# A change to a kernel

A Trainium2 kernel in Tile for eight cores. Each change is traced through the code before it is run; then its result is given, and at the end why.

## The inputs

From the reference program:

~~~python
kernel_name = 'mk_conv_seq_d1_conv_nhwc512_a6ee92'
_drawn_inputs = setup_float32
def setup_float32(seed: int = 0):
    np.random.seed(seed)
    _w = jnp.asarray
    def _rec_inputs():
        import jax
        import jax.numpy as jnp
        _gk = jax.random.key(0)
        x = 7.22e-05 + 1 * jax.random.normal(jax.random.fold_in(_gk, 1), (16, 32, 32, 512), jnp.float32)
        return x
    x = _rec_inputs()
    def _L0_conv_setup():
        import jax, jax.numpy as jnp
        import numpy as np
        N_HEADS = 8
        D_HEAD = 64
        SCALE = D_HEAD ** (-0.5)
        key = jax.random.key(0)
        k1, k2, k3 = jax.random.split(key, 3)
        B, H, W, C = (16, 32, 32, 512)
        ft = jax.random.normal(k1, (B, H, W, C), dtype=jnp.float32)
        w_qkv = jax.random.normal(k2, (C, N_HEADS * D_HEAD * 3), dtype=jnp.float32) * C ** (-0.5)
        b_qkv = jnp.zeros((N_HEADS * D_HEAD * 3,), dtype=jnp.float32)
        w_out = jax.random.normal(k3, (N_HEADS * D_HEAD, C), dtype=jnp.float32) * (N_HEADS * D_HEAD) ** (-0.5)
        b_out = jnp.zeros((C,), dtype=jnp.float32)
        return {'ft': ft, 'w_qkv': w_qkv, 'b_qkv': b_qkv, 'w_out': w_out, 'b_out': b_out}
    _L0_conv_all = _L0_conv_setup()
    _L0_conv_in = {k: v for k, v in _L0_conv_all.items() if k in ('w_qkv', 'b_qkv', 'w_out', 'b_out', )}
    del _L0_conv_all
    return {
        "x": x,
        "L0_conv_w_qkv": _L0_conv_in["w_qkv"],
        "L0_conv_b_qkv": _L0_conv_in["b_qkv"],
        "L0_conv_w_out": _L0_conv_in["w_out"],
        "L0_conv_b_out": _L0_conv_in["b_out"],
    }
def setup_float32(seed=0):
    import zlib
    import numpy as np
    out = dict(_drawn_inputs(seed))
    spreads = {'L0_conv_b_qkv': (0.0, 0.1), 'L0_conv_b_out': (0.0, 0.1)}
    factors = {}
    for name, (base, spread) in spreads.items():
        noise = np.random.default_rng([zlib.crc32(name.encode()), seed]).standard_normal(out[name].shape)
        drawn = base * np.exp(spread * noise) if base else spread * noise
        out[name] = jnp.asarray(drawn.astype(out[name].dtype))
    for name, factor in factors.items():
        out[name] = (out[name] * factor).astype(out[name].dtype)
    return out
def setup_inputs():
    return {k: jnp.asarray(v).astype(jnp.bfloat16) for k, v in setup_float32(0).items()}
~~~

## The kernel

This version passes the check below.

~~~python
from concourse import mybir
from concourse.libnrt import PhysicalAddress, get_dma_mask_from_physical, logical_to_physical_core_id
from concourse.masks import make_identity
BF = mybir.dt.bfloat16
F32 = mybir.dt.float32
ALU = mybir.AluOpType
ACTF = mybir.ActivationFunctionType
ET = mybir.EngineType
NB = 2
NH = 8
NP = 4
D = 64
SCALE = D ** -0.5
RMIN, RMAX = 1e-30, 1e25
def input_shard_spec():
    return {"x": (("core_a", "core_b", "hbm"), None, None, None)}
def kernel(tc, ins, outs):
    nc = tc.nc
    x = ins["x"]
    wqkv, bqkv = ins["L0_conv_w_qkv"], ins["L0_conv_b_qkv"]
    wout, bout = ins["L0_conv_w_out"], ins["L0_conv_b_out"]
    out = outs[0]
    xv = x[:, :, :, :].rearrange("b h w c -> (b h w) c").rearrange("(t p) c -> p t c", p=128)
    ov = out[:, :, :, :].rearrange("b h w c -> (b h w) c").rearrange("(r t p) c -> r t p c", r=8, p=128)
    stages = [(2 * s, 2) for s in range(7)] + [(14, 1), (15, 1)]
    stage_of = {t0 + n - 1: s for s, (t0, n) in enumerate(stages)}
    wv = wqkv[:, :].rearrange("(cc p) n -> p cc n", p=128)
    wov = wout[:, :].rearrange("(cc p) n -> p cc n", p=128)
    HALF = (slice(0, 64), slice(64, 128))
    land2 = nc.dram_tensor("reland", [7, 16, 128, 512], BF)
    land = [nc.dram_tensor(f"land{s}", [7, n, 128, 512], BF) for s, (t0, n) in enumerate(stages)]
    with tc.sbuf_pool(name="const", bufs=1) as cst, tc.sbuf_pool(name="work", bufs=2) as wk, \
            tc.psum_pool(name="psum", bufs=2) as ps, \
            tc.collective(replica_groups=[list(range(8))],
                          shared_outs=[t[:, :, :, :] for t in land] + [land2[:, :, :, :], (flags := cst.tile([128, 8, 16], BF, name="flags"))[:]],
                          sems=len(stages) + 2) as coll:
        mm = nc.tensor.matmul
        xs = [[cst.tile([128, 4, 512], BF, name=f"x{b}{h}") for h in range(2)] for b in range(NB)]
        w = [cst.tile([128, 4, 384], BF, name=f"w{p}") for p in range(NP)]
        wo = cst.tile([128, 4, 512], BF, name="wo")
        brow4 = cst.tile([4, 384], BF, name="brow4")
        brow = cst.tile([4, 2, 128], BF, name="brow")
        bvrow = cst.tile([1, 8, 64], BF, name="bvrow")
        borow = cst.tile([1, 512], BF, name="borow")
        ident = cst.tile([128, 128], BF, name="ident")
        make_identity(nc, ident[:])
        def loadw(eng, p):
            eng.dma_start(out=w[p][:], in_=wv[:, :, 384 * p:384 * p + 384])
        for t2 in range(2):
            nc.sync.dma_start(out=xs[0][0][:, 2 * t2:2 * t2 + 2, :], in_=xv[:, 2 * t2:2 * t2 + 2, :])
        loadw(nc.scalar, 0)
        nc.scalar.dma_start(out=brow4[:], in_=bqkv[:].rearrange("(p n) -> p n", p=NP))
        nc.scalar.dma_start(out=bvrow[:], in_=bqkv[:].rearrange("(o h t d) -> t o h d", o=1, h=8, t=3)[2])
        nc.scalar.dma_start(out=borow[:], in_=bout[:].rearrange("(o n) -> o n", o=1))
        nc.sync.dma_start(out=xs[0][1][:], in_=xv[:, 4:8, :])
        for p in range(1, NP):
            loadw(nc.sync, p)
        for h in range(2):
            nc.sync.dma_start(out=xs[1][h][:], in_=xv[:, 8 + 4 * h:12 + 4 * h, :])
        nc.sync.dma_start(out=wo[:], in_=wov)
        warm = cst.tile([128, 640], BF, name="warm")
        nc.vector.memset(warm[:], 0.0)
        ones = cst.tile([1, 128], BF, name="ones")
        nc.vector.memset(ones[:], 1.0)
        bias = cst.tile([128, 2, 4], F32, name="bias")
        bvb = cst.tile([128, 512], F32, name="bvb")
        bob = cst.tile([128, 512], F32, name="bob")
        wqk = [cst.tile([128, 4, 2, 128], BF, name=f"wqk{p}") for p in range(NP)]
        xT = [[cst.tile([128, 4, 512], BF, name=f"xT{b}{h}", tag=f"xT{h}") for h in range(2)] for b in range(NB)]
        QT = [[[cst.tile([128, 512], BF, name=f"q{b}{p}{h}") for h in range(2)] for p in range(NP)] for b in range(NB)]
        KT = [[[cst.tile([128, 512], BF, name=f"k{b}{p}{h}") for h in range(2)] for p in range(NP)] for b in range(NB)]
        V = [[[cst.tile([128, 4, 2, D + 1], BF, name=f"v{b}{p}{h}") for h in range(2)] for p in range(NP)] for b in range(NB)]
        R = [[cst.tile([128, 2, 512], BF, name=f"r{b}{q}") for q in range(4)] for b in range(NB)]
        xb = [[cst.tile([128, 512], F32, name=f"xb{b}{t}") for t in range(8)] for b in range(NB)]
        rc = cst.tile([128, 36, 4], F32, name="rc")
        nc.vector.memset(rc[:], 1.0)
        onecol = cst.tile([128, 1], BF, name="onecol")
        nc.vector.memset(onecol[:], 1.0)
        for b in range(NB):
            for p in range(NP):
                for h in range(2):
                    nc.gpsimd.memset(V[b][p][h][:, :, :, D:D + 1], 1.0)
        def acc():
            return ps.tile([128, 512], F32, name="f", tag="f")
        def accb():
            return ps.tile([128, 1024], BF, name="fb", tag="f")
        def f_xT(b, h, t2, eng=None):
            a = accb()
            d = a[:].rearrange("p (c n) -> p c n", c=4)
            for t in range(2):
                for cc in range(4):
                    nc.tensor.transpose(d[:, cc, t * 128:t * 128 + 128], xs[b][h][:, 2 * t2 + t, cc * 128:cc * 128 + 128], ident[:])
            dst = xT[b][h][:, :, 256 * t2:256 * t2 + 256]
            if eng is nc.scalar:
                nc.scalar.copy(dst, d)
            else:
                nc.vector.tensor_copy(dst, d)
            yield
        def f_qk(b, p, kind, h, eng=None):
            a = acc()
            for cc in range(4):
                mm(a[:], lhsT=wqk[p][:, cc, kind, :], rhs=xT[b][h][:, cc, :], start=cc == 0, stop=cc == 3)
                if cc == 1:
                    yield
            dst = (QT, KT)[kind][b][p][h][:]
            if eng is nc.scalar:
                nc.scalar.activation(dst, a[:], ACTF.Identity, bias=bias[:, kind, p:p + 1])
            else:
                nc.vector.tensor_scalar_add(dst, a[:], bias[:, kind, p:p + 1])
            yield
        def f_v(b, p, h):
            a = acc()
            wsel = w[p][:].rearrange("p c (h t d) -> p c h t d", h=2, t=3)
            for t in range(4):
                for cc in range(4):
                    mm(a[:, t * 128:t * 128 + 128], lhsT=xT[b][h][:, cc, t * 128:t * 128 + 128], rhs=wsel[:, cc, :, 2, :],
                       start=t == 0 and cc == 0, stop=cc == 3, skip_group_check=True)
                if t == 1:
                    yield
            nc.vector.tensor_tensor(V[b][p][h][:, :, :, 0:D], a[:].rearrange("p (t h d) -> p t h d", t=4, h=2),
                                    bvb[:, 128 * p:128 * p + 128].rearrange("p (h d) -> p h d", h=2).unsqueeze(1).to_broadcast([128, 4, 2, D]), op=ALU.add)
            yield
        def run(gen):
            for _ in gen:
                pass
        RT = {}
        made = {}
        slot = [0]
        mine = {}
        def f_rT(b, t0, n):
            a = accb()
            d = a[:, 0:512 * n].rearrange("p (t c n) -> p t c n", t=n, c=4)
            for t in range(n):
                for hc in range(4):
                    nc.tensor.transpose(d[:, t, hc, :], R[b][(t0 + t) // 2][:, (t0 + t) % 2, hc * 128:hc * 128 + 128], ident[:])
            rt = wk.tile([128, n, 4, 128], BF, name="rt", tag="rt", bufs=3, padded_shape=[128, 2, 4, 128])
            nc.vector.tensor_copy(rt[:], d)
            for t in range(n):
                RT[b, t0 + t] = rt[:, t]
                made[b, t0 + t] = slot[0]
            yield
        def f_out(b, t, redo=None):
            s = next(i for i, (t0, n) in enumerate(stages) if t0 <= 8 * b + t < t0 + n)
            t0, n = stages[s]
            j = 8 * b + t - t0
            if j == 0 and redo is None:
                mine[s] = wk.tile([128, n, 512], BF, name="mine", tag="mine", bufs=9, padded_shape=[128, 2, 512])
            a = acc()
            for hc in range(4):
                mm(a[:], lhsT=RT[b, t][:, hc, :], rhs=wo[:, hc, :], start=hc == 0, stop=hc == 3)
                if hc == 1:
                    yield
            nc.vector.tensor_tensor(mine[s][:, j, :] if redo is None else redo, a[:], xb[b][t][:], op=ALU.add)
            if j == n - 1 and redo is None:
                send(s)
            yield
        def root_args(arm):
            root_phys = logical_to_physical_core_id(arm.logical - arm.logical % 8, arm.node_id_4)
            root = PhysicalAddress.from_phys(root_phys, node_id=arm.node_id_4)
            return dict(pid=root.pnc, routing_id=root.rid, dma_engine_mask=get_dma_mask_from_physical(arm.pa.phys, root_phys))
        def root_inc(arm):
            root_phys = logical_to_physical_core_id(arm.logical, arm.node_id_4)
            srcs = [logical_to_physical_core_id(arm.logical + r, arm.node_id_4) for r in range(1, 8)]
            return sum(bin(get_dma_mask_from_physical(src, root_phys)).count("1") for src in srcs)
        def send(s):
            t0, n = stages[s]
            for arm in tc.SwitchCoreId([ET.Pool, ET.SP], n=256):
                rank = arm.logical % 8
                if rank:
                    coll.remote_dma(land[s][rank - 1].rearrange("t p c -> p t c"), mine[s][:], remote_sem=coll.sems[s], **root_args(arm))
                else:
                    if s == 0:
                        coll.wait_entry_barrier(synchronizes=[t[:, :, :, :] for t in land])
                    nc.sync.dma_start(out=ov[0, t0:t0 + n].rearrange("t p c -> p t c"), in_=mine[s][:])
                    coll.wait_inc(coll.sems[s], root_inc(arm), acquire=[land[s][:, :, :, :]])
                    nc.sync.dma_start(out=ov[1:8, t0:t0 + n].rearrange("r t (a p) c -> r t a (p c)", p=16),
                                      in_=land[s][:, :, :, :].rearrange("r t (a p) c -> r t a (p c)", p=16))
        def guard_send():
            lim = cst.tile([128, 2], F32, name="lim")
            bad = cst.tile([128, 2], F32, name="bad")
            myflag = cst.tile([128, 16], BF, name="myflag")
            rcf = rc[:].rearrange("p a b -> p (a b)")
            nc.vector.tensor_reduce(lim[:, 0:1], rcf, axis=mybir.AxisListType.X, op=ALU.min)
            nc.vector.tensor_reduce(lim[:, 1:2], rcf, axis=mybir.AxisListType.X, op=ALU.max)
            nc.vector.tensor_single_scalar(bad[:, 0:1], lim[:, 0:1], RMIN, op=ALU.is_ge)
            nc.vector.tensor_single_scalar(bad[:, 1:2], lim[:, 1:2], RMAX, op=ALU.is_le)
            nc.vector.tensor_tensor(bad[:, 0:1], bad[:, 0:1], bad[:, 1:2], op=ALU.mult)
            nc.vector.tensor_scalar(out=myflag[:], in0=bad[:, 0:1].to_broadcast([128, 16]), scalar1=-1.0, scalar2=1.0, op0=ALU.mult, op1=ALU.add)
            coll.remote_dma_broadcast_einops(flags[:], myflag[:], remote_sem=coll.sems[len(stages)], repeat="R p f -> S p R f")
        def guard_recv():
            coll.wait_inc(coll.sems[len(stages)], 16, acquire=[flags[:]])
            anyf = cst.tile([128, 1], BF, name="anyf")
            nc.vector.tensor_reduce(anyf[:], flags[:].rearrange("p r f -> p (r f)"), axis=mybir.AxisListType.X, op=ALU.max)
            tot = ps.tile([1, 1], F32, name="tot", tag="av")
            mm(tot[:], lhsT=anyf[:], rhs=onecol[:], start=True, stop=True)
            toti = cst.tile([1, 1], mybir.dt.int32, name="toti")
            nc.vector.tensor_copy(toti[:], tot[:])
            return nc.values_load(toti[0:1, 0:1], min_val=0, max_val=128)
        def safe_path():
            for b in range(NB):
                for p in range(NP):
                    for h in range(2):
                        for t in range(8):
                            s = ps.tile([128, 1024], F32, name="s2", tag="s")
                            for kh in range(2):
                                mm(s[:, 512 * kh:512 * kh + 512], lhsT=QT[b][p][t // 4][HALF[h], t % 4 * 128:t % 4 * 128 + 128],
                                   rhs=KT[b][p][kh][HALF[h], :], start=True, stop=True)
                            mx = wk.tile([128, 2], F32, name="mx", tag="mx")
                            nc.vector.tensor_reduce(mx[:, 0:1], s[:], axis=mybir.AxisListType.X, op=ALU.max)
                            nc.vector.tensor_single_scalar(mx[:, 1:2], mx[:, 0:1], -SCALE, op=ALU.mult)
                            pq = wk.tile([128, 1024], BF, name="pq", tag="P", bufs=5)
                            nc.scalar.activation(pq[:], s[:], ACTF.Exp, scale=SCALE, bias=mx[:, 1:2])
                            a = accb()
                            for kt in range(8):
                                nc.tensor.transpose(a[:, kt * 128:kt * 128 + 128], pq[:, kt * 128:kt * 128 + 128], ident[:])
                            pt = wk.tile([128, 1024], BF, name="pt", tag="P", bufs=5)
                            nc.vector.tensor_copy(pt[:], a[:])
                            o = ps.tile([128, D + 1], F32, name="o2", tag="av")
                            for kt in range(8):
                                mm(o[:], lhsT=pt[:, kt * 128:kt * 128 + 128], rhs=V[b][p][kt // 4][:, kt % 4, h, :], start=kt == 0, stop=kt == 7)
                            r = wk.tile([128, 1], F32, name="r2", tag="r2")
                            nc.vector.reciprocal(r[:], o[:, D:D + 1])
                            c = (2 * p + h) * D
                            nc.vector.tensor_scalar_mul(R[b][t // 2][:, t % 2, c:c + D], o[:, 0:D], r[:])
                for t in range(0, 8, 2):
                    run(f_rT(b, t, 2))
                    for i in (t, t + 1):
                        run(f_out(b, i, xs[b][i // 4][:, i % 4, :]))
            for arm in tc.SwitchCoreId([ET.Pool, ET.SP], n=256):
                rank = arm.logical % 8
                sem = coll.sems[len(stages) + 1]
                for j in range(4):
                    src = xs[j // 2][j % 2]
                    if rank:
                        coll.remote_dma(land2[rank - 1, 4 * j:4 * j + 4].rearrange("t p c -> p t c"), src[:], remote_sem=sem, **root_args(arm))
                    else:
                        nc.sync.dma_start(out=ov[0, 4 * j:4 * j + 4].rearrange("t p c -> p t c"), in_=src[:])
                if rank == 0:
                    coll.wait_inc(sem, 4 * root_inc(arm), acquire=[land2[:, :, :, :]])
                    nc.sync.dma_start(out=ov[1:8], in_=land2[:, :, :, :])
        units = [(0, p, 2 * q, 2) for p in range(NP) for q in range(4)]
        units += [(1, p, 2 * q, 2) for p in range(NP) for q in range(2)]
        units += [(1, p, 4, 2) for p in range(NP)]
        units += [(1, p, t, 1) for t in (6, 7) for p in range(NP)]
        steps = [(u, j) for u in range(len(units)) for j in range(2 * units[u][3])]
        P = {}
        AV = {}
        ready = {}
        def qk(i):
            u, j = steps[i]
            b, p, t0, n = units[u]
            nk = 4 // n
            s = ps.tile([128, 2, nk, 128 * n], F32, name="s", tag="s")
            for k in range(nk):
                kt = nk * j + k
                for h in range(2):
                    mm(s[:, h, k, :], lhsT=KT[b][p][kt // 4][HALF[h], kt % 4 * 128:kt % 4 * 128 + 128],
                       rhs=QT[b][p][t0 // 4][HALF[h], t0 % 4 * 128:t0 % 4 * 128 + 128 * n], start=True, stop=True, skip_group_check=True)
            P[i] = wk.tile([128, 2, nk, 128 * n], BF, name="P", tag="P", bufs=5)
            nc.scalar.activation(P[i][:].rearrange("p a b c -> p (a b c)"), s[:].rearrange("p a b c -> p (a b c)"), ACTF.Exp, scale=SCALE)
        def av(i, g):
            u, j = steps[i]
            b, p, t0, n = units[u]
            nk = 4 // n
            if j == 0:
                AV[u] = ps.tile([128, n, 2, D + 1], F32, name="av", tag="av")
            a = AV[u]
            pt = P.pop(i)
            for k in range(nk):
                kt = nk * j + k
                for t in range(n):
                    for h in range(2):
                        mm(a[:, t, h, :], lhsT=pt[:, h, k, t * 128:t * 128 + 128], rhs=V[b][p][kt // 4][:, kt % 4, h, :],
                           start=kt == 0 and t == 0 and h == 0, stop=kt == 7, skip_group_check=True)
            if kt == 7:
                r = rc[:, u, 0:2 * n].rearrange("p (t h) -> p t h", t=n)
                nc.vector.reciprocal(r, a[:, :, :, D])
                nc.vector.tensor_tensor(R[b][t0 // 2][:, t0 % 2:t0 % 2 + n].rearrange("p t (h d) -> p t h d", h=8)[:, :, 2 * p:2 * p + 2, :], a[:, :, :, 0:D],
                                        r.unsqueeze(3).to_broadcast([128, n, 2, D]), op=ALU.mult)
                if p == 3:
                    ready[b, t0] = g
        fill = []
        credit = 0.0
        def add(dl, cost, fn, *a, rel=None):
            gen = fn(*a)
            for _ in range(2 if cost == 1 else 1):
                fill.append((dl, min(cost, .5), gen, rel, a[:2] if fn is f_out else None))
        def fillers(g, want):
            nonlocal credit
            slot[0] += 1
            while fill:
                dl, cost, gen, rel, src = fill[0]
                if not want(dl):
                    break
                if rel is not None and (rel not in ready or g <= ready[rel]):
                    credit = min(credit, .5)
                    break
                if src is not None and made[src] == slot[0]:
                    break
                fill.pop(0)
                next(gen)
                credit -= cost
        def pair(b, p, c0):
            add(c0 - 1, 1, f_qk, b, p, 0, 0)
            add(c0 - 1, 1, f_qk, b, p, 1, 0)
            add(c0, 1, f_qk, b, p, 1, 1)
            add(c0, 1, f_v, b, p, 0)
            add(c0 + 1, 1, f_v, b, p, 1)
        for c2 in range(2):
            add(0, .5, f_xT, 0, 1, c2)
        pair(0, 0, 0)
        del fill[2:6]
        add(3, 1, f_qk, 0, 0, 0, 1)
        for p in range(1, 4):
            pair(0, p, 8 * p)
            add(8 * p + 3, 1, f_qk, 0, p, 0, 1)
        for h in range(2):
            for c2 in range(2):
                add(29, .5, f_xT, 1, h, c2)
        for p in range(4):
            pair(1, p, 32 + 4 * p)
        for p in range(4):
            add(47 + 2 * p, 1, f_qk, 1, p, 0, 1)
        for b, t0, n, dl in [(0, 0, 2, 35), (0, 2, 2, 38), (0, 4, 2, 41), (0, 6, 2, 45), (1, 0, 2, 50), (1, 2, 2, 54), (1, 4, 2, 59), (1, 6, 1, 62), (1, 7, 1, 999)]:
            add(dl, .25 * n, f_rT, b, t0, n, rel=(b, t0))
            for t in range(n):
                add(dl, 1, f_out, b, t0 + t, rel=(b, t0))
        fill.sort(key=lambda f: f[0])
        with tc.manual_schedule(engines={ET.PE, ET.Activation, ET.DVE}):
            wm = ps.tile([128, 512], F32, name="wm", tag="av")
            for _ in range(6):
                mm(wm[:], lhsT=warm[:, 0:128], rhs=warm[:, 128:640], start=True, stop=True)
            run(f_xT(0, 0, 0))
            run(f_xT(0, 0, 1, nc.scalar))
            nc.vector.tensor_copy(wqk[0][:].rearrange("p c t (h d) -> p c t h d", h=2), w[0][:].rearrange("p c (h t d) -> p c t h d", h=2, t=3)[:, :, 0:2])
            q0, k0 = f_qk(0, 0, 0, 0), f_qk(0, 0, 1, 0, nc.scalar)
            next(q0)
            next(k0)
            nc.vector.tensor_copy(brow[:].rearrange("p t (h d) -> p t h d", h=2), brow4[:].rearrange("p (h t d) -> p t h d", h=2, t=3)[:, 0:2])
            bp = ps.tile([128, 2, 4], BF, name="bp", tag="av")
            for t in range(2):
                nc.tensor.transpose(bp[:, t, :], brow[:, t, :], ident[0:4, 0:4])
            nc.vector.tensor_copy(bias[:], bp[:])
            next(q0)
            next(k0)
            for row, dst in ((bvrow[:].rearrange("o h d -> o (h d)"), bvb), (borow[:], bob)):
                bb = ps.tile([128, 512], F32, name="bb", tag="av")
                mm(bb[:], lhsT=ones[:], rhs=row, start=True, stop=True)
                nc.vector.tensor_copy(dst[:], bb[:])
            for b in range(NB):
                for t in range(8):
                    nc.gpsimd.tensor_tensor(xb[b][t][:], xs[b][t // 4][:, t % 4, :], bob[:], op=ALU.add)
            NC = len(steps) // 2
            for g in range(NC + 1):
                for i in (2 * g, 2 * g + 1):
                    if g < NC:
                        qk(i)
                rate = tot = 0.0
                for dl, cost, *_r in fill:
                    tot += cost
                    if dl < 900:
                        rate = max(rate, tot / max(1, dl - g + 1))
                credit += rate
                fillers(g, lambda dl: dl <= g)
                for i in (2 * g - 2, 2 * g - 1):
                    if i >= 0:
                        av(i, g)
                if g < 3:
                    for p in (g + 1,):
                        nc.vector.tensor_copy(wqk[p][:].rearrange("p c t (h d) -> p c t h d", h=2), w[p][:].rearrange("p c (h t d) -> p c t h d", h=2, t=3)[:, :, 0:2])
                fillers(g, lambda dl: credit >= .5)
            guard_send()
            for dl, cost, gen, rel, src in fill:
                next(gen)
        with tc.If(guard_recv() > 0):
            safe_path()
~~~

## The check

Each version is built for the chip and then run in the instruction-level simulator with its race detector on. The run must end, and the outputs must be finite and agree with the reference within bounds. A version can fail by a data race, a semaphore race, a deadlock, NaN or inf, wrong values, a read of memory that it has not written, or a refusal by the build. The simulator fills memory that was never written with NaN and refuses most reads of bytes that still belong to an earlier tile. Tile gives a tile its slot at its first write; tiles of one tag take their slots in the order in which the code first writes them, while other ready work may be reordered; a deadlock over slots is found when the kernel is built.

## Change 1, to the kernel above

~~~diff
--- before.py
+++ after.py
@@ -281,25 +281,24 @@
                     ready[b, t0] = g
         fill = []
         credit = 0.0
-        def add(dl, cost, fn, *a, rel=None):
+        def add(dl, cost, fn, *a, rel=0):
             gen = fn(*a)
             for _ in range(2 if cost == 1 else 1):
-                fill.append((dl, min(cost, .5), gen, rel, a[:2] if fn is f_out else None))
-        def fillers(g, want):
-            nonlocal credit
-            slot[0] += 1
-            while fill:
-                dl, cost, gen, rel, src = fill[0]
-                if not want(dl):
-                    break
-                if rel is not None and (rel not in ready or g <= ready[rel]):
-                    credit = min(credit, .5)
-                    break
-                if src is not None and made[src] == slot[0]:
-                    break
-                fill.pop(0)
-                next(gen)
-                credit -= cost
+                fill.append((dl, min(cost, .5), gen, rel))
+        def place(ncyc, late):
+            level = .5
+            while True:
+                todo = list(fill)
+                plan = [[] for _ in range(ncyc)]
+                for g in reversed(range(ncyc)):
+                    room = level if g < late else .5
+                    while todo and todo[-1][0] >= g and (room >= todo[-1][1] - .01 or todo[-1][3] >= g):
+                        piece = todo.pop()
+                        room -= piece[1]
+                        plan[g].insert(0, piece)
+                if not todo:
+                    return plan
+                level += .125
         def pair(b, p, c0):
             add(c0 - 1, 1, f_qk, b, p, 0, 0)
             add(c0 - 1, 1, f_qk, b, p, 1, 0)
@@ -321,10 +320,11 @@
             pair(1, p, 32 + 4 * p)
         for p in range(4):
             add(47 + 2 * p, 1, f_qk, 1, p, 0, 1)
-        for b, t0, n, dl in [(0, 0, 2, 35), (0, 2, 2, 38), (0, 4, 2, 41), (0, 6, 2, 45), (1, 0, 2, 50), (1, 2, 2, 54), (1, 4, 2, 59), (1, 6, 1, 62), (1, 7, 1, 999)]:
-            add(dl, .25 * n, f_rT, b, t0, n, rel=(b, t0))
+        for b, t0, n, r, dl in [(0, 0, 2, 27, 35), (0, 2, 2, 29, 38), (0, 4, 2, 31, 41), (0, 6, 2, 33, 45), (1, 0, 2, 47, 50), (1, 2, 2, 49, 54),
+                                (1, 4, 2, 57, 60), (1, 6, 1, 61, 63)]:
+            add(dl - 1, .25 * n, f_rT, b, t0, n, rel=r)
             for t in range(n):
-                add(dl, 1, f_out, b, t0 + t, rel=(b, t0))
+                add(dl, 1, f_out, b, t0 + t, rel=r + 1)
         fill.sort(key=lambda f: f[0])
         with tc.manual_schedule(engines={ET.PE, ET.Activation, ET.DVE}):
             wm = ps.tile([128, 512], F32, name="wm", tag="av")
@@ -351,26 +351,24 @@
                 for t in range(8):
                     nc.gpsimd.tensor_tensor(xb[b][t][:], xs[b][t // 4][:, t % 4, :], bob[:], op=ALU.add)
             NC = len(steps) // 2
+            plan = place(NC, 56) + [[]]
             for g in range(NC + 1):
                 for i in (2 * g, 2 * g + 1):
                     if g < NC:
                         qk(i)
-                rate = tot = 0.0
-                for dl, cost, *_r in fill:
-                    tot += cost
-                    if dl < 900:
-                        rate = max(rate, tot / max(1, dl - g + 1))
-                credit += rate
-                fillers(g, lambda dl: dl <= g)
+                first = [f for j, f in enumerate(plan[g]) if f[0] == g or j < len(plan[g]) // 2]
+                for f in first:
+                    next(f[2])
                 for i in (2 * g - 2, 2 * g - 1):
                     if i >= 0:
                         av(i, g)
                 if g < 3:
                     for p in (g + 1,):
                         nc.vector.tensor_copy(wqk[p][:].rearrange("p c t (h d) -> p c t h d", h=2), w[p][:].rearrange("p c (h t d) -> p c t h d", h=2, t=3)[:, :, 0:2])
-                fillers(g, lambda dl: credit >= .5)
+                for f in plan[g][len(first):]:
+                    next(f[2])
             guard_send()
-            for dl, cost, gen, rel, src in fill:
-                next(gen)
+            run(f_rT(1, 7, 1))
+            run(f_out(1, 7))
         with tc.If(guard_recv() > 0):
             safe_path()
~~~

### Trace

1. The diff, hunk by hunk.
 - `add` changes the default `rel=None` to `rel=0`, and fill entries become `(dl, cost, gen, rel)`.
 - `fillers` goes, with its `ready` and `made` tests. `place(ncyc, late)` builds a static plan backwards from the last cycle.
 - The `f_rT`/`f_out` list gets integer releases (27 to 61). `f_rT` has deadline `dl - 1`, `f_out` has release `r + 1`. The (1,7) entry leaves the list.
 - The main loop calls `place(NC, 56)`, runs `first` before `av`, and runs the rest after the `wqk` copies.
 - The tail becomes `run(f_rT(1, 7, 1))` and `run(f_out(1, 7))`.
 - No tile, tag, bank, semaphore or shape is declared differently. What moves is the program order of reads and writes of `wqk`, `R`, `xT`, `QT`, `KT`, `V`, and of tags `f`, `rt`, `mine`.

2. Cycle count. The units give 16 × 4 + 8 × 4 + 4 × 4 + 8 × 2 = 128 steps, so `NC` = 64 and `place` walks g = 63 down to 0.

3. Piece count.
 - `pair(0,0,0)` adds 10 pieces, and `del fill[2:6]` removes the four of deadline -1 (Q and K of half 0, run by hand). That leaves 6.
 - Seven other pairs give 70, the Q half-1 entries 16, `f_xT` 6, `f_rT` 8, `f_out` 30. The total is 136.
 - No deadline below 0 remains.
 - Nearly all pieces cost .5, so at `level = .5` an unforced cycle takes one.

4. Question: does `level += .125` ever run, as 136 pieces over 64 cycles would need? The acceptance test is `todo[-1][0] >= g and (room >= todo[-1][1] - .01 or todo[-1][3] >= g)`. At g = 0 every deadline is at least 0, and every `rel` is at least 0 because the default is now 0. The second alternative is therefore true for every remaining piece. All leftovers go into `plan[0]`, `todo` is empty, and the first pass returns. The level never rises above .5.

5. Trip at the end of the list, by hand.
 - g = 63: second piece of `f_out(1,6)`. g = 62: its first piece. g = 61: `f_rT(1,6)`, cost .25.
 - g = 60, 59: two `f_out` pieces of (1,4) and (1,5). g = 58: one by room, and one forced since `rel` 58 >= 58. g = 57: `f_rT(1,4)`.
 - g = 56, 55: nothing, as the next deadline is 54.
 This part respects its releases.

6. Middle trip.
 - g = 54 to 51: four `f_out` pieces for (1,2) and (1,3). g = 50: `f_rT(1,2)`.
 - g = 49 to 46: the Q half-1 pieces of p = 3 and p = 2.
 - Only at g = 45 do the `f_out` pieces of (1,0) and (1,1) reach the top. Release 48 >= 45 forces all four, and `f_rT(1,0)` with release 47 follows into g = 45.
 The test forces a piece at or below its release, but cannot stop it from sinking under it behind unforced pieces.

7. Does g = 45 matter? Unit (1,3,0,2) is u = 22, steps 88 to 91, so its `qk` is in cycles 44 and 45. Its last `av`, which writes columns 384 to 511 of `R[1][0]`, is in cycle 46. `f_rT(1,0)` transposes all four column blocks of `R[1][0]` in cycle 45. Block hc = 3 has no writer yet.

8. Lower trips.
 - g = 44 to 41: Q half 1 of p = 1, 0. g = 40 to 37: `f_out` of (0,6),(0,7). g = 36, 35: V(1,3,1). g = 34: `f_rT(0,6)`. g = 33 to 26: the eight other pair(1,3) pieces.
 - g = 25: the four deadline-41 `f_out` pieces forced (one by room). g = 24, 23: V(1,2,1), then `f_rT(0,4)` forced at 23. g = 22 to 15: eight pair(1,2) pieces.
 - g = 14: four `f_out` and `f_rT(0,2)`. g = 13 to 8: V(1,1,1), then the four deadline-36 pieces; at 8 the four `f_out` of (0,0),(0,1) are also forced.
 - g = 7 to 4: the deadline-35 Q/K pieces, then `f_rT(0,0)` at 4. g = 3, 2: V(1,0,1). g = 1: one deadline-32 piece.
 At cycle 4, `R[0][0]` has had only its p = 0 columns written (unit 0, `av` in cycles 1 and 2). `f_rT(0,0)` reads columns of p = 1 to 3 that nothing wrote.

9. What is left for g = 0: three pieces of deadline 32, four of 31, four `f_xT` of batch 1, and the 46 pieces of batch 0. That is 57, and insertion at position 0 keeps sorted order.

10. Execution of cycle 0. `first` takes `f[0] == g or j < len(plan[g]) // 2`, so the first 28. In order: six of deadline 0, two of 1, two of 3, then the twelve of pair (0,1), beginning with `f_qk(0,1,0,0)`, then six of p = 2. `f_qk` issues `mm(a[:], lhsT=wqk[p][:, cc, kind, :], ...)`.
 The only writer of `wqk[1]` is the `tensor_copy` under `if g < 3`, which comes after `first` and after `av` in the same cycle. `wqk[2]` is written in cycle 1 and `wqk[3]` in cycle 2; only `wqk[0]` precedes the loop.
 So the stationary operand of the first p = 1 matmul has no earlier writer in the traced code. `manual_schedule` covers PE and DVE, and a dependence built from traced accesses cannot place the read behind a later write. This read meets an unwritten tile.

11. Could the copy happen to land first? Tile tracks accesses in traced order, so the later copy is a write after that read, to be held behind it. The tile also has no first write, hence no slot, at the read. The second half of `plan[0]` likewise runs p = 2 and p = 3 projections before their copies. The finding does not depend on timing.

12. Other places.
 - `xT[1][h]` shares tag `xT{h}` with bufs=1, but its `f_xT` pieces have deadline 29 and follow every batch-0 reader (at most 27) in the list. No slot cycle comes from it.
 - Half pieces of one generator stay adjacent or in order, so each `acc()` tile is finished before the next is opened.
 - Each `f_rT` still precedes its `f_out`, so `RT[b, t]` exists when used.
 - The tail makes tile (1,7) after the last `av` of cycle 64, which closes that read.
 - `guard_send` still comes after all reciprocals, and sends still happen once per stage, so `root_inc` counts match.

13. Weighing. Certain on every schedule, and met first: the cycle-0 matmul of `f_qk(0,1,0,0)` on `wqk[1]` before its copy. Behind it are the early transposes of `R[0][0]` in cycle 4 and `R[1][0]` in cycle 45, also reads of unwritten bytes. NaN in the output would be only a later consequence. The expected failure is a read of never-written memory, at the build's check of the tile or in the simulator.

Verdict before the run: it reads memory that it has not written, or goes out of bounds (chance of passing: 3 in 100).

### Result

The version read memory that it had not written, or went out of bounds.

~~~text
concourse.bass_interp.WorkerFailure: Worker process crashed during simulation: 1 (exit code 1), 2 (exit code 1), 3 (exit code 1), 4 (exit code 1), 5 (exit code 1), 6 (exit code 1), 7 (exit code 1), 8 (exit code 1)
Worker 1 raised RuntimeError: Attempt to read data for sbuf tensor wqk1_146 (id: 27) accessed memory that's uninitialized
(The other workers' errors are in this exception's `raised`, and on stderr.)
~~~

## Trying a fix

Steps 4 and 10 found it: `wqk1_146` is the `wqk[1]` read by the forced cycle-0 projection, before its copy. Steps 7 and 8 found the same slip on `R`. `place` must reject such plans and let `level` rise.

~~~diff
--- before.py
+++ after.py
@@ -297,5 +297,5 @@
                         room -= piece[1]
                         plan[g].insert(0, piece)
-                if not todo:
+                if not todo and not any(f[0] for f in plan[0]) and all(f[3] <= g for g, part in enumerate(plan) for f in part):
                     return plan
                 level += .125
~~~

Levels below 1.5 are rejected: level 1.0 still puts `f_out(0,1)` at cycle 26, under release 28. At 1.5 cycle 0 holds only its six deadline-0 pieces, p = 1 projections start at cycle 6, and `f_rT(0,0)` and `f_rT(1,0)` land at 29 and 49. List order is kept, so one filler accumulator is open at a time. The remaining risk is a hidden fault in the new tail. Chance of passing: 91 in 100.

The patched version passed the check.

The run confirms that `place` now returns a plan whose reads all follow their writers; the patched version was not run on a chip. It cures the fault: the test moves pieces and mutes nothing. It gives up the half-unit pace before cycle 56: by count up to three pieces share a cycle in cycles 1 to 55, and six share cycle 0. `f[0]` only stands in for the copy of `wqk[p]`; a release on the projections would say it directly. The two added conditions were not tested apart.

## Why change 1 failed

A read must come after its tile's writer in program order, because Tile builds dependences from accesses in the order traced. Before the change, `fillers(g, lambda dl: dl <= g)` ran only due pieces before the `wqk` copy, credit paced the rest after it, and `rel not in ready or g <= ready[rel]` held back the reads of `R`. A chip would be harmed too (not run): the code multiplies by bytes that nothing has written yet.

The trace in hindsight. Steps 4 and 10 decided it.

False numbers:
- Step 6: "Only at g = 45"; after the second p = 2 piece, g = 46 already forces those `f_out` pieces and `f_rT(1,0)`.
- Step 7: "in cycle 45"; it is 46, still before that cycle's `av`.
- Step 8 gives its cycles one to three too low throughout (its "g = 44 to 41" is 45 to 42, the forcing at "g = 25" is at 27 with none by room, and all four deadline-32 pieces fall in cycles 4 to 1): `f_rT(0,0)` "at 4" is 7, `f_rT(0,2)` at "g = 14" is 17, `f_rT(0,4)` "at 23" is 25.
- Step 9: "three pieces of deadline 32" is zero, and "57" is 54.
- Step 10: "the first 28" is 27, so "six of p = 2" is five.
- Step 13 repeats cycles 4 and 45; they are 7 and 46.

Step 11 guessed at the slot; the simulator, not the build, raised the error. The early `R` reads are absent from the patched version.

To carry over. When dynamic gating becomes a static backward plan, check that each piece carries a release that puts it after its last producer in program order; the same cycle will do only where the piece is issued behind that producer. Check also that the plan enforces releases of pieces hidden behind others, especially in cycle 0, where a zero default admits everything.
